# A change to a kernel

A Trainium2 kernel in Tile for eight cores. Each change is traced through the code before it is run; then its result is given, and at the end why.

## The reference

~~~python
import numpy as np
import jax
import jax.numpy as jnp
def _softmax(x, axis=-1):
    return jax.nn.softmax(x, axis=axis)
def _gelu(x):
    return jax.nn.gelu(x, approximate=True)
def _silu(x):
    return jax.nn.silu(x)
def _sigmoid(x):
    return jax.nn.sigmoid(x)
def _layernorm(x, axis=-1, eps=1e-05):
    m = jnp.mean(x, axis=axis, keepdims=True)
    v = jnp.var(x, axis=axis, keepdims=True)
    return (x - m) / jnp.sqrt(v + eps)
def _scatter_add(tgt, idx, src, axis=0):
    return tgt.at[idx].add(src)
def _segment_sum(src, seg, n):
    return jax.ops.segment_sum(src, seg, n)
kernel_name = 'mk_prb_d1_jaxref_r8_2b400a'
def setup_float32(seed: int=0):
    np.random.seed(seed)
    _w = jnp.asarray
    def _L0_attn_setup():
        import jax, jax.numpy as jnp
        import numpy as np
        B, S, D, H, F = (4, 1024, 128, 16, 64)
        DK = D // H
        EPS = 1e-06
        def _heads(x, W, b):
            y = jnp.einsum('bsd,de->bse', x, W) + b
            return y.reshape(x.shape[0], x.shape[1], H, DK).transpose(0, 2, 1, 3)
        key = jax.random.key(0)
        ks = jax.random.split(key, 6)
        scale = 1.0 / np.sqrt(D)
        x = jax.random.normal(ks[0], (B, S, D), dtype=jnp.float32)
        Wq = jax.random.normal(ks[1], (D, D), dtype=jnp.float32) * scale
        Wk = jax.random.normal(ks[2], (D, D), dtype=jnp.float32) * scale
        Wv = jax.random.normal(ks[3], (D, D), dtype=jnp.float32) * scale
        Wo = jax.random.normal(ks[4], (D, D), dtype=jnp.float32) * scale
        rw = jax.random.normal(ks[5], (H, DK, F), dtype=jnp.float32) / np.sqrt(DK)
        zb = jnp.zeros((D,), dtype=jnp.float32)
        return {'x': x, 'Wq': Wq, 'bq': zb, 'Wk': Wk, 'bk': zb, 'Wv': Wv, 'bv': zb, 'Wo': Wo, 'bo': zb, 'rw': rw}
    _L0_attn_in = _L0_attn_setup()
    def _L0_ffn_setup():
        import jax, jax.numpy as jnp
        import numpy as np
        E, H, I = (8, 128, 512)
        B, S = (4, 256)
        key = jax.random.key(0)
        k0, k1, k2, k3 = jax.random.split(key, 4)
        s = 0.02
        return {'hidden_states': jax.random.normal(k0, (B, S, H), dtype=jnp.float32), 'w1': jax.random.normal(k1, (E, H, I), dtype=jnp.float32) * s, 'b1': jnp.zeros((E, I), dtype=jnp.float32), 'w2': jax.random.normal(k2, (E, I, H), dtype=jnp.float32) * s, 'b2': jnp.zeros((E, H), dtype=jnp.float32), 'wr': jax.random.normal(k3, (H, E), dtype=jnp.float32) * s, 'br': jnp.zeros((E,), dtype=jnp.float32)}
    _L0_ffn_in = _L0_ffn_setup()
    _d = {'L0_attn_x': _L0_attn_in['x'], 'L0_attn_Wq': _L0_attn_in['Wq'], 'L0_attn_bq': _L0_attn_in['bq'], 'L0_attn_Wk': _L0_attn_in['Wk'], 'L0_attn_bk': _L0_attn_in['bk'], 'L0_attn_Wv': _L0_attn_in['Wv'], 'L0_attn_bv': _L0_attn_in['bv'], 'L0_attn_Wo': _L0_attn_in['Wo'], 'L0_attn_bo': _L0_attn_in['bo'], 'L0_attn_rw': _L0_attn_in['rw'], 'L0_ffn_w1': _L0_ffn_in['w1'], 'L0_ffn_b1': _L0_ffn_in['b1'], 'L0_ffn_w2': _L0_ffn_in['w2'], 'L0_ffn_b2': _L0_ffn_in['b2'], 'L0_ffn_wr': _L0_ffn_in['wr'], 'L0_ffn_br': _L0_ffn_in['br']}
    _x0 = _d['L0_attn_x']
    _d['L0_attn_x'] = jax.random.normal(jax.random.fold_in(jax.random.key(0), 1), (16, 256, 128), dtype=_x0.dtype)
    del _x0
    return _d
def reference_float32(L0_attn_x, L0_attn_Wq, L0_attn_bq, L0_attn_Wk, L0_attn_bk, L0_attn_Wv, L0_attn_bv, L0_attn_Wo, L0_attn_bo, L0_attn_rw, L0_ffn_w1, L0_ffn_b1, L0_ffn_w2, L0_ffn_b2, L0_ffn_wr, L0_ffn_br):
    def _L0_attn_ref(x, Wq, bq, Wk, bk, Wv, bv, Wo, bo, rw):
        import jax, jax.numpy as jnp
        import numpy as np
        B, S, D, H, F = (4, 1024, 128, 16, 64)
        DK = D // H
        EPS = 1e-06
        def _heads(x, W, b):
            y = jnp.einsum('bsd,de->bse', x, W) + b
            return y.reshape(x.shape[0], x.shape[1], H, DK).transpose(0, 2, 1, 3)
        q = _heads(x, Wq, bq)
        k = _heads(x, Wk, bk)
        v = _heads(x, Wv, bv)
        qp = jax.nn.relu(jnp.einsum('bhsd,hdf->bhsf', q, rw)) + EPS
        kp = jax.nn.relu(jnp.einsum('bhsd,hdf->bhsf', k, rw)) + EPS
        kv = jnp.einsum('bhsf,bhsd->bhfd', kp, v)
        qkv = jnp.einsum('bhsf,bhfd->bhsd', qp, kv)
        norm = jnp.einsum('bhsf,bhf->bhs', qp, kp.sum(axis=2))
        out = qkv / (norm[..., None] + EPS)
        out = out.transpose(0, 2, 1, 3).reshape(x.shape[0], x.shape[1], D)
        return jnp.einsum('bsd,de->bse', out, Wo) + bo
    def _L0_ffn_ref(hidden_states, w1, b1, w2, b2, wr, br):
        import jax, jax.numpy as jnp
        import numpy as np
        E, H, I = (8, 128, 512)
        B, S = (4, 256)
        b, s, h = hidden_states.shape
        x = hidden_states.reshape(-1, h)
        logits = x @ wr + br
        probs = jax.nn.softmax(logits, axis=-1)
        top_p, top_i = jax.lax.top_k(probs, 2)
        gate = top_p[:, 0] / (top_p[:, 0] + top_p[:, 1])
        top1 = top_i[:, 0]
        out = jnp.zeros_like(x)
        n_experts = w1.shape[0]
        for e in range(n_experts):
            hmid = jax.nn.gelu(x @ w1[e] + b1[e], approximate=False)
            hout = hmid @ w2[e] + b2[e]
            mask = top1 == e
            out = out + jnp.where(mask[:, None], hout * gate[:, None], 0.0)
        return out.reshape(b, s, h)
    x = L0_attn_x
    xn = _layernorm(x, axis=-1)
    x = x + _L0_attn_ref(xn, L0_attn_Wq, L0_attn_bq, L0_attn_Wk, L0_attn_bk, L0_attn_Wv, L0_attn_bv, L0_attn_Wo, L0_attn_bo, L0_attn_rw) + _L0_ffn_ref(xn, L0_ffn_w1, L0_ffn_b1, L0_ffn_w2, L0_ffn_b2, L0_ffn_wr, L0_ffn_br)
    return x
_drawn_inputs = setup_float32
def setup_float32(seed=0):
    import zlib
    import numpy as np
    out = dict(_drawn_inputs(seed))
    spreads = {'L0_attn_bq': (0.0, 0.8),
     'L0_attn_bk': (0.0, 0.8),
     'L0_attn_bv': (0.0, 0.1),
     'L0_attn_bo': (0.0, 0.1),
     'L0_ffn_b1': (0.0, 0.636),
     'L0_ffn_b2': (0.0, 0.1),
     'L0_ffn_br': (0.0, 0.1)}
    factors = {}
    for name, (base, spread) in spreads.items():
        noise = np.random.default_rng([zlib.crc32(name.encode()), seed]).standard_normal(out[name].shape)
        drawn = base * np.exp(spread * noise) if base else spread * noise
        out[name] = jnp.asarray(drawn.astype(out[name].dtype))
    for name, factor in factors.items():
        out[name] = (out[name] * factor).astype(out[name].dtype)
    return out
def setup_inputs():
    return {k: jnp.asarray(v).astype(jnp.bfloat16) for k, v in setup_float32(0).items()}
def reference(**inputs):
    out = reference_float32(**{k: v.astype(jnp.float32) for k, v in inputs.items()})
    return jax.tree.map(lambda v: v.astype(jnp.bfloat16), out)
~~~

## The kernel

This version passes the check below.

~~~python
import concourse.bass as bass
import concourse.tile as tile
from concourse import mybir
from concourse.libnrt import ArmIdentity, get_dma_mask_from_physical
F32 = mybir.dt.float32
F16 = mybir.dt.float16
BF = mybir.dt.bfloat16
I32 = mybir.dt.int32
U16 = mybir.dt.uint16
ACTF = mybir.ActivationFunctionType
OP = mybir.AluOpType
AX = mybir.AxisListType
PE, ACT, DVE = mybir.EngineType.PE, mybir.EngineType.Activation, mybir.EngineType.DVE
POOL, SP = mybir.EngineType.Pool, mybir.EngineType.SP
EPS = 1e-6
def input_shard_spec():
    return {"L0_attn_x": (("core_a", "core_b", "hbm"), None, None)}
def kernel(tc, ins, outs):
    nc = tc.nc
    x = ins["L0_attn_x"]
    out = outs[0]
    phys_of = {ArmIdentity(k, n=128).logical: ArmIdentity(k, n=128).pa for k in range(128)}
    with (
        tc.tile_pool(name="w", bufs=1) as wp,
        tc.tile_pool(name="ps", bufs=8, space=bass.MemoryType.PSUM) as pp,
    ):
        def sb(shape, dt, name):
            return wp.tile(shape, dt, name=name)
        def mm(shape=(128, 512), dt=F32, name="mm"):
            return pp.tile(list(shape), dt, name=name, tag="mm")
        order = tc.manual_schedule(engines={PE, ACT, DVE, POOL, SP})
        order.__enter__()
        xs = sb([128, 4, 128], BF, "xs")
        wr = sb([128, 8], BF, "wr")
        rwl = sb([128, 64], BF, "rwl")
        brb = sb([128, 8], BF, "brb")
        bqk = sb([128, 2], BF, "bqk")
        bvb = sb([128, 128], BF, "bvb")
        bob = sb([128, 128], BF, "bob")
        b1p = sb([128, 512], BF, "b1p")
        b2p = sb([128, 128], BF, "b2p")
        ones = sb([128, 128], BF, "ones")
        epst = sb([128, 1], F32, "epst")
        dum = sb([128, 2], F32, "dum")
        nc.vector.memset(epst[:], 1e-5)
        nc.scalar.activation(out=dum[:, 0:1], in_=epst[:], func=ACTF.Sqrt)
        nc.vector.memset(ones[:], 1.0)
        nc.vector.memset(b1p[:], 0.0)
        nc.vector.memset(b2p[:], 0.0)
        w1 = sb([128, 8, 512], BF, "w1")
        w2 = sb([128, 8, 512], BF, "w2")
        W = {k: sb([128, 128], BF, k) for k in ("Wk", "Wq", "Wv", "Wo")}
        def ldw(k):
            nc.sync.dma_start(out=W[k][:], in_=ins["L0_attn_" + k][:, :])
        nc.sync.dma_start(out=xs[:].rearrange("p (b j) d -> p b (j d)", b=2), in_=x.rearrange("b (p j) d -> p b (j d)", p=128))
        def bcast(k, n):
            return ins[k].rearrange("(o d) -> o d", o=1).to_broadcast([128, n])
        def up_w(a, b):
            nc.sync.dma_start(out=w1[:, a:b, :], in_=ins["L0_ffn_w1"][a:b].rearrange("e k i -> k e i"))
        with nc.allow_non_contiguous_dma(reason="bias columns"):
            nc.sync.dma_start(out=wr[:], in_=ins["L0_ffn_wr"][:, :])
            nc.sync.dma_start(out=brb[:], in_=bcast("L0_ffn_br", 8))
            ldw("Wk")
            up_w(0, 2)
            nc.sync.dma_start(out=rwl[:], in_=ins["L0_attn_rw"].rearrange("h k f -> (h k) f"))
            nc.sync.dma_start(out=bqk[:, 1:2], in_=ins["L0_attn_bk"].rearrange("(p o) -> p o", o=1))
            ldw("Wq")
            nc.sync.dma_start(out=bqk[:, 0:1], in_=ins["L0_attn_bq"].rearrange("(p o) -> p o", o=1))
        up_w(2, 4)
        ldw("Wv")
        nc.sync.dma_start(out=b1p[0:8, :], in_=ins["L0_ffn_b1"][:, :])
        up_w(4, 6)
        nc.sync.dma_start(out=b1p[32:40, :], in_=ins["L0_ffn_b1"][:, :])
        nc.sync.dma_start(out=bvb[:], in_=bcast("L0_attn_bv", 128))
        up_w(6, 8)
        nc.sync.dma_start(out=b2p[0:8, :], in_=ins["L0_ffn_b2"][:, :])
        nc.sync.dma_start(out=b2p[32:40, :], in_=ins["L0_ffn_b2"][:, :])
        nc.sync.dma_start(out=bob[:], in_=bcast("L0_attn_bo", 128))
        ldw("Wo")
        for g in range(2):
            nc.sync.dma_start(out=w2[:, g * 4:g * 4 + 4, :].rearrange("p e (c d) -> p e c d", c=4), in_=ins["L0_ffn_w2"][g * 4:g * 4 + 4].rearrange("e (p c) d -> p e c d", p=128))
        w1v = w1[:].rearrange("k e (p c) -> k e c p", c=4)
        w2v = w2[:].rearrange("p e (c d) -> p e c d", c=4)
        b1v = b1p[:].rearrange("k (p c) -> k c p", c=4)
        ltp = sb([128, 4, 128], BF, "ltp")
        nc.vector.memset(ltp[:], 0.0)
        epsm = sb([128, 128], BF, "epsm")
        nc.vector.memset(epsm[:], EPS)
        vaug = sb([128, 4, 16, 9], BF, "vaug")
        nc.vector.memset(vaug[:].rearrange("p c h d -> p (c h) d")[:, :, 8:9], 1.0)
        cm = sb([128, 128], BF, "cm")
        nc.gpsimd.memset(cm[:], -1.0 / 128)
        ident = sb([128, 128], BF, "ident")
        nc.gpsimd.memset(ident[:], 1.0)
        nc.gpsimd.affine_select(out=ident[:], in_=ident[:], pattern=[[-1, 128]], compare_op=OP.is_equal, fill=0.0, base=0, channel_multiplier=1)
        nc.gpsimd.affine_select(out=cm[:], in_=cm[:], pattern=[[-1, 128]], compare_op=OP.not_equal, fill=127.0 / 128, base=0, channel_multiplier=1)
        ec = sb([128, 2, 8], F32, "ec")
        nc.gpsimd.iota(ec[:], pattern=[[1, 2], [1, 8]], base=0, channel_multiplier=0, allow_small_or_imprecise_dtypes=True)
        tri = sb([128, 128], BF, "tri")
        nc.gpsimd.memset(tri[:], 1.0)
        nc.gpsimd.affine_select(out=tri[:], in_=tri[:], pattern=[[1, 128]], compare_op=OP.is_gt, fill=0.0, base=0, channel_multiplier=-1)
        hm = sb([128, 16], BF, "hm")
        nc.gpsimd.memset(hm[:], 1.0)
        nc.gpsimd.affine_select(out=hm[:], in_=hm[:], pattern=[[-8, 16]], compare_op=OP.is_ge, fill=0.0, base=0, channel_multiplier=1)
        nc.gpsimd.affine_select(out=hm[:], in_=hm[:], pattern=[[8, 16]], compare_op=OP.is_ge, fill=0.0, base=7, channel_multiplier=-1)
        m2 = sb([128, 2], F32, "m2")
        nc.gpsimd.memset(m2[:], 1.0)
        nc.gpsimd.affine_select(out=m2[:, 0:1], in_=m2[:, 0:1], pattern=[[0, 1]], compare_op=OP.is_gt, fill=0.0, base=64, channel_multiplier=-1)
        nc.gpsimd.affine_select(out=m2[:, 1:2], in_=m2[:, 1:2], pattern=[[0, 1]], compare_op=OP.is_ge, fill=0.0, base=-64, channel_multiplier=1)
        sgn = sb([128, 1], F32, "sgn")
        nc.gpsimd.memset(sgn[:], 1.0)
        nc.gpsimd.affine_select(out=sgn[:], in_=sgn[:], pattern=[[0, 1]], compare_op=OP.is_ge, fill=-1.0, base=31, channel_multiplier=-1)
        cst = sb([128, 2, 8], BF, "cst")
        nc.gpsimd.memset(cst[:], 4.0)
        nc.gpsimd.memset(cst[:, 0, 0:7], 0.0)
        neg = sb([128, 128], BF, "neg")
        nc.gpsimd.memset(neg[:], -1.0)
        sd = sb([1, 2, 3], F32, "sd")
        nc.gpsimd.memset(sd[:, 0, :], 1.0)
        nc.gpsimd.memset(sd[:, 1, :], -1.0)
        vals = sb([1, 22], I32, "vals")
        vf = sb([1, 22], F32, "vf")
        nc.gpsimd.memset(vf[:, 20:21], 1.0)
        nc.gpsimd.memset(vf[:, 21:22], -1.0)
        iot = sb([128, 512], F16, "iot")
        nc.gpsimd.iota(iot[:], pattern=[[1, 512]], base=0, channel_multiplier=0, allow_small_or_imprecise_dtypes=True)
        h4 = sb([128, 4], BF, "h4")
        nc.gpsimd.tensor_tensor(out=h4[:], in0=hm[:, 0:4], in1=hm[:, 4:8], op=OP.add)
        junk = mm()
        def warm(n):
            for _ in range(n):
                nc.tensor.matmul(junk[:, 0:128], lhsT=ones[:], rhs=ones[:], start=True, stop=True)
        warm(18)
        xTp = mm(dt=BF)
        for c in range(4):
            nc.tensor.transpose(xTp[:, c * 128:(c + 1) * 128], xs[:, c, :], ident[:])
        lpq = mm((128, 5, 8))
        lp, lq = lpq[:, 4, :], lpq[:, 0:4, :]
        nc.tensor.matmul(lp, lhsT=cm[:], rhs=wr[:], start=True, stop=True)
        warm(7)
        wh = sb([128, 8], BF, "wh")
        wl = sb([128, 8], BF, "wl")
        xT = sb([128, 512], BF, "xT")
        nc.scalar.activation(out=xT[:], in_=xTp[:], func=ACTF.Copy)
        st = sb([128, 4, 6], F32, "st")
        mv = sb([128, 4, 2], F32, "mv")
        for c in range(4):
            nc.vector.bn_stats(out=st[:, c, :], in_=xs[:, c, :])
        nc.vector.tensor_copy(out=wh[:], in_=lp)
        for c in range(4):
            nc.vector.bn_aggr(out=mv[:, c, :], in_=st[:, c, :])
            if c == 1:
                nc.vector.tensor_tensor(out=wl[:], in0=lp, in1=wh[:], op=OP.subtract)
        sg = sb([128, 4], F32, "sg")
        rstd = sb([128, 4], F32, "rstd")
        nmr = sb([128, 4], F32, "nmr")
        nc.scalar.activation(out=sg[:], in_=mv[:, :, 1], func=ACTF.Sqrt, bias=epst[:, 0:1])
        nc.scalar.activation(out=dum[:, 1:2], in_=epst[:], func=ACTF.Gelu)
        nc.vector.reciprocal(out=rstd[:], in_=sg[:])
        for c in range(4):
            nc.tensor.matmul(lq[:, c, :], lhsT=xT[:, c * 128:(c + 1) * 128], rhs=wh[:], start=True, stop=False)
            nc.tensor.matmul(lq[:, c, :], lhsT=xT[:, c * 128:(c + 1) * 128], rhs=wl[:], start=False, stop=True)
        xnTp = mm(dt=BF)
        L = sb([128, 4, 8], F32, "L")
        m8 = sb([128, 4, 8], F32, "m8")
        ix = sb([128, 4, 8], U16, "ix")
        M = sb([128, 4, 8], BF, "M")
        for c in range(4):
            nc.vector.scalar_tensor_tensor(out=L[:, c, :], in0=brb[:], scalar=sg[:, c:c + 1], in1=lq[:, c, :], op0=OP.mult, op1=OP.add)
        nc.vector.scalar_tensor_tensor(out=nmr[:], in0=mv[:, :, 0], scalar=-1.0, in1=rstd[:], op0=OP.mult, op1=OP.mult)
        xn = sb([128, 4, 128], BF, "xn")
        for c in (2, 3):
            nc.gpsimd.tensor_scalar(out=xn[:, c, :], in0=xs[:, c, :], scalar1=rstd[:, c:c + 1], scalar2=nmr[:, c:c + 1], op0=OP.mult, op1=OP.add)
        nc.scalar.activation(out=xn[:, 1, :], in_=xs[:, 1, :], func=ACTF.Identity, bias=nmr[:, 1:2], scale=rstd[:, 1:2])
        warm(8)
        warm(3)
        nc.gpsimd.tensor_tensor(out=h4[:], in0=h4[:], in1=hm[:, 8:12], op=OP.add)
        nc.gpsimd.tensor_tensor(out=h4[:], in0=h4[:], in1=hm[:, 12:16], op=OP.add)
        BD = sb([128, 4, 64], BF, "BD")
        nc.gpsimd.tensor_tensor(out=BD[:], in0=rwl[:].unsqueeze(1).to_broadcast([128, 4, 64]), in1=h4[:].unsqueeze(2).to_broadcast([128, 4, 64]), op=OP.mult)
        bd = BD[:].rearrange("p h f -> p (h f)")
        for c in range(4):
            nc.vector.max(out=m8[:, c, :], in_=L[:, c, :])
        for c in range(4):
            nc.vector.max_index(out=ix[:, c, :], in_max=m8[:, c, :], in_values=L[:, c, :])
        nc.vector.tensor_scalar(out=xn[:, 0, :], in0=xs[:, 0, :], scalar1=rstd[:, 0:1], scalar2=nmr[:, 0:1], op0=OP.mult, op1=OP.add)
        nc.vector.tensor_tensor(out=ltp[:].rearrange("p c (a e) -> p c a e", a=4)[:, :, 0:2, 0:8], in0=ix[:, :, 0:1].unsqueeze(3).to_broadcast([128, 4, 2, 8]), in1=ec[:].unsqueeze(1).to_broadcast([128, 4, 2, 8]), op=OP.is_lt)
        nc.vector.tensor_tensor(out=M[:], in0=ix[:, :, 0:1].to_broadcast([128, 4, 8]), in1=ec[:, 0, :].unsqueeze(1).to_broadcast([128, 4, 8]), op=OP.is_equal)
        xnT = sb([128, 512], BF, "xnT")
        g = sb([128, 4], F32, "g")
        nc.vector.tensor_tensor(out=g[:], in0=m8[:, :, 0], in1=m8[:, :, 1], op=OP.subtract)
        nc.vector.tensor_tensor(out=g[:], in0=g[:], in1=rstd[:], op=OP.mult)
        tg = sb([128, 4], BF, "tg")
        gs = sb([128, 4], F32, "gs")
        qT = sb([128, 512], BF, "qT")
        kT = sb([128, 512], BF, "kT")
        kp = sb([128, 4, 1024], BF, "kp")
        qp = sb([128, 8, 512], BF, "qp")
        kvb = sb([128, 2, 8, 2, 9], BF, "kvb")
        att = sb([128, 4, 16, 8], BF, "att")
        va = vaug[:].rearrange("p c h d -> p c (h d)")
        def proj(t, wn, i):
            p = mm()
            nc.tensor.matmul(p[:], lhsT=W[wn][:], rhs=xnT[:], start=True, stop=True)
            nc.scalar.activation(out=t[:], in_=p[:], func=ACTF.Identity, bias=bqk[:, i:i + 1])
        def vproj():
            p = mm()
            for c in range(4):
                nc.tensor.matmul(p[:, c * 128:(c + 1) * 128], lhsT=xnT[:, c * 128:(c + 1) * 128], rhs=W["Wv"][:], start=True, stop=True)
            return lambda: nc.vector.tensor_tensor(out=vaug[:, :, :, 0:8], in0=p[:].rearrange("p (c h d) -> p c h d", c=4, d=8), in1=bvb[:].rearrange("p (h d) -> p h d", d=8).unsqueeze(1).to_broadcast([128, 4, 16, 8]), op=OP.add)
        def relu(o, i, act, eps):
            if act:
                nc.scalar.activation(out=o, in_=i, func=ACTF.Relu)
            else:
                nc.vector.tensor_scalar(out=o, in0=i, scalar1=0.0, scalar2=EPS if eps else None, op0=OP.max, op1=OP.add if eps else OP.bypass)
        def kfeat(b, on):
            ps = [mm((128, 2, 256)) for _ in range(4)]
            for c in range(2):
                for r in range(4):
                    t = (2 * b + c) * 128
                    nc.tensor.matmul(ps[r][:, c, :], lhsT=kT[32 * r:32 * r + 32, t:t + 128], rhs=bd[32 * r:32 * r + 32, :], start=True, stop=True, skip_group_check=True)
            assert on in ("dada", "adad")
            kplain.append(on.index("a"))
            return [lambda r=r: relu(kp[:, 2 * b:2 * b + 2, r * 256:(r + 1) * 256], ps[r][:], on[r] == "a", True) for r in range(4)]
        plain, kplain = [], []
        def qfeat(k, on):
            ps = [mm() for _ in range(4)]
            for r in range(4):
                nc.tensor.matmul(ps[r][:], lhsT=bd[32 * r:32 * r + 32, k * 128:(k + 1) * 128], rhs=qT[32 * r:32 * r + 32, :], start=True, stop=True)
            assert on in ("dada", "adad")
            plain.append((k, on.index("a")))
            return [lambda r=r: relu(qp[:, 2 * r + k, :], ps[r][:], on[r] == "a", True) for r in range(4)]
        def run(fs):
            for f in fs:
                f()
        def kvmat(b):
            kvp = mm((128, 144))
            r = kplain[b]
            for c in (2 * b, 2 * b + 1):
                nc.tensor.matmul(kvp[:].rearrange("p (r d) -> p r d", d=36)[:, r::2, :], lhsT=epsm[:], rhs=va[:, c, :].rearrange("p (r d) -> p r d", d=36)[:, r::2, :], start=(c == 2 * b), stop=False, skip_group_check=True)
            for c in (2 * b, 2 * b + 1):
                for j in range(8):
                    nc.tensor.matmul(kvp[:, j * 18:(j + 1) * 18], lhsT=kp[:, c, j * 128:(j + 1) * 128], rhs=va[:, c, j * 18:(j + 1) * 18], start=False, stop=(j == 7 and c == 2 * b + 1), skip_group_check=True)
            nc.vector.tensor_tensor(out=kvb[:, b], in0=kvp[:].rearrange("p (j t d) -> p j t d", t=2, d=9), in1=m2[:].unsqueeze(1).unsqueeze(3).to_broadcast([128, 8, 2, 9]), op=OP.mult)
        def qkv(b):
            kb = kvb[:, b].rearrange("p j t d -> p (j t d)")
            op_ = mm((128, 2, 144))
            kp4, op4 = kb.rearrange("p (r k d) -> p r k d", k=2, d=18), op_[:].rearrange("p c (r k d) -> p c r k d", k=2, d=18)
            for cc in range(2):
                for n, (k, r) in enumerate(plain):
                    nc.tensor.matmul(op4[:, cc, r::2, k, :], lhsT=epsm[:], rhs=kp4[:, r::2, k, :], start=(cc == 0 and n == 0), stop=False, skip_group_check=True)
                c = 2 * b + cc
                for j in range(8):
                    nc.tensor.matmul(op_[:, cc, j * 18:(j + 1) * 18], lhsT=qp[:, j, c * 128:(c + 1) * 128], rhs=kb[:, j * 18:(j + 1) * 18], start=False, stop=True, skip_group_check=True)
            o4 = op_[:].rearrange("p c (h d) -> p c h d", d=9)
            rn = sb([128, 2, 16], F32, f"rn{b}")
            return [
                lambda: nc.vector.tensor_scalar_add(out=rn[:], in0=o4[:, :, :, 8], scalar1=EPS),
                lambda: nc.vector.reciprocal(out=rn[:], in_=rn[:]),
                lambda: nc.vector.tensor_tensor(out=att[:, 2 * b:2 * b + 2], in0=o4[:, :, :, 0:8], in1=rn[:].unsqueeze(3).to_broadcast([128, 2, 16, 8]), op=OP.mult),
            ]
        def xtr(*cs):
            for c in cs:
                nc.tensor.transpose(xnTp[:, c * 128:(c + 1) * 128], xn[:, c, :], ident[:])
        xtr(2, 0, 3, 1)
        nc.scalar.activation(out=xnT[:], in_=xnTp[:], func=ACTF.Copy)
        nc.scalar.activation(out=tg[:], in_=g[:], func=ACTF.Tanh, scale=0.5)
        q = mm((128, 64))
        qv = q[:, 0:32].rearrange("p (c e) -> p c e", e=8)
        for c in range(4):
            nc.tensor.matmul(qv, lhsT=ones[:, 0:128], rhs=ltp[:, c, 0:8].unsqueeze(1).to_broadcast([128, 4, 8]), start=(c == 0), stop=False, skip_group_check=True)
        for c in range(3):
            nc.tensor.matmul(qv[:, c + 1:4, :], lhsT=ones[:, 0:128], rhs=M[:, c, :].unsqueeze(1).to_broadcast([128, 3 - c, 8]), start=False, stop=False, skip_group_check=True)
        nc.tensor.matmul(qv, lhsT=tri[:], rhs=M[:], start=False, stop=True, skip_group_check=True)
        tqt = mm((128, 28))
        tq = tqt[:, 0:16].rearrange("p (a b) -> p a b", a=2)
        nc.tensor.matmul(tq, lhsT=ones[:], rhs=cst[:], start=True, stop=False, skip_group_check=True)
        for c in range(4):
            nc.tensor.matmul(tq[:, 0, 0:7], lhsT=ones[:], rhs=ltp[:, c, 1:8], start=False, stop=False, skip_group_check=True)
            nc.tensor.matmul(tq[:, 1, 0:7], lhsT=neg[:], rhs=ltp[:, c, 7:0:-1], start=False, stop=(c == 3), skip_group_check=True)
            nc.tensor.matmul(tqt[:, 16:17], lhsT=ltp[:, c, :], rhs=ones[:, 0:1], start=False, stop=(c == 3), skip_group_check=True)
        mq = sb([128, 4, 8], F32, "mq")
        nc.vector.tensor_tensor(out=mq[:], in0=qv, in1=M[:], op=OP.mult)
        pos = sb([128, 4], F32, "pos")
        nc.vector.tensor_reduce(out=pos[:], in_=mq[:], axis=AX.X, op=OP.add)
        P = sb([128, 4, 512], BF, "P")
        T = sb([1, 2, 8], F32, "T")
        ends = sb([1, 2], I32, "ends")
        z = sb([1, 2, 8], F32, "z")
        zt = sb([1, 2, 8], F32, "zt")
        thr = sb([128, 1], F32, "thr")
        inn, outr = T[:, :, 0:3], T[:, :, 1:4]
        some = sb([1, 2, 3], F32, "some")
        om = sb([1, 2, 3], F32, "om")
        two = sb([1, 2, 3], F32, "two")
        df = sb([1, 2, 3], F32, "df")
        ti = sb([1, 2, 3], F32, "ti")
        vv = lambda k: vf[:, 6 * k:6 * k + 6].rearrange("o (a b) -> o a b", a=2)
        def slots(c):
            nc.vector.tensor_scalar(out=P[:, c, :], in0=iot[:], scalar1=pos[:, c:c + 1], scalar2=None, op0=OP.is_equal)
        nc.vector.tensor_copy(out=T[:], in_=tq[0:1])
        nc.vector.tensor_copy(out=thr[:], in_=tqt[:, 16:17])
        slots(0)
        nc.vector.tensor_tensor(out=some[:], in0=outr, in1=inn, op=OP.is_gt)
        nc.vector.scalar_tensor_tensor(out=df[:], in0=inn, scalar=2.0, in1=outr, op0=OP.mult, op1=OP.subtract)
        slots(1)
        nc.vector.scalar_tensor_tensor(out=two[:], in0=df[:], scalar=0.0, in1=some[:], op0=OP.is_ge, op1=OP.mult)
        nc.gpsimd.tensor_scalar(out=z[:], in0=T[:], scalar1=0.0, scalar2=None, op0=OP.is_equal)
        nc.gpsimd.tensor_tensor(out=vv(2), in0=inn, in1=sd[:], op=OP.mult)
        nc.gpsimd.tensor_scalar(out=om[:], in0=outr, scalar1=1.0, scalar2=None, op0=OP.max)
        nc.gpsimd.tensor_tensor(out=ti[:], in0=two[:], in1=inn, op=OP.mult)
        nc.gpsimd.tensor_scalar(out=vv(1), in0=two[:], scalar1=1.0, scalar2=None, op0=OP.add)
        nc.gpsimd.tensor_tensor(out=vv(0), in0=om[:], in1=ti[:], op=OP.subtract)
        nc.vector.scalar_tensor_tensor(out=zt[:], in0=z[:], scalar=1000.0, in1=T[:], op0=OP.mult, op1=OP.add)
        slots(2)
        nc.vector.tensor_reduce(out=vf[:, 18:20], in_=zt[:], axis=AX.X, op=OP.min)
        with nc.allow_low_precision(reason="a count of at most 7"):
            nc.vector.tensor_reduce(out=ends[:], in_=z[:], axis=AX.X, op=OP.add)
        slots(3)
        nc.gpsimd.tensor_copy(out=vals[:], in_=vf[:])
        oh = sb([128, 512], BF, "oh")
        nc.vector.tensor_scalar(out=oh[:], in0=iot[:], scalar1=thr[:, 0:1], scalar2=sgn[:, 0:1], op0=OP.is_ge, op1=OP.mult)
        xsp = [mm((128, 256)) for _ in range(2)]
        xsT = sb([128, 512], BF, "xsT")
        def scatter(c):
            for s in range(2):
                nc.tensor.matmul(xsp[s][:], lhsT=xn[:, c, :], rhs=P[:, c, s * 256:(s + 1) * 256], start=(c == 0), stop=(c == 3))
        def gates(c):
            for k in range(4):
                nc.tensor.matmul(q[:, 32 + k:33 + k], lhsT=P[:, c, k * 128:(k + 1) * 128], rhs=tg[:, c:c + 1], start=(c == 0 and k == 0), stop=(c == 3), skip_group_check=True)
        warm(4)
        proj(kT, "Wk", 1)
        proj(qT, "Wq", 0)
        scatter(0)
        gates(0)
        vadd = vproj()
        scatter(1)
        gates(1)
        scatter(2)
        gates(2)
        scatter(3)
        kf = kfeat(0, "adad")
        gates(3)
        nc.vector.tensor_copy(out=xsT[:, 0:256], in_=xsp[0][:])
        nc.scalar.activation(out=xsT[:, 256:512], in_=xsp[1][:], func=ACTF.Copy)
        run(kf)
        vadd()
        nc.vector.tensor_scalar(out=gs[:], in0=q[:, 32:36], scalar1=0.5, scalar2=0.5, op0=OP.mult, op1=OP.add)
        why = "clamped to the window by the max and min above"
        _, fe = nc.values_load_multi_w_load_instructions(ends[0:1, 0:2], engines=[POOL], min_val=0, max_val=7, skip_runtime_bounds_check_because=why)
        wf1 = sb([128, 2, 512], BF, "wf1")
        wf2 = sb([128, 2, 512], BF, "wf2")
        for s in range(2):
            nc.gpsimd.tensor_copy(out=wf1[:, s, :], in_=w1[:, bass.ds(fe[s] if s == 0 else 7 - fe[s], 1), :].squeeze(1))
        for s in range(2):
            nc.gpsimd.tensor_copy(out=wf2[:, s, :], in_=w2[:, bass.ds(fe[s] if s == 0 else 7 - fe[s], 1), :].squeeze(1))
        wf1v = wf1[:].rearrange("k e (p c) -> k e c p", c=4)
        wf2v = wf2[:].rearrange("p e (c d) -> p e c d", c=4)
        xb = sb([128, 4, 128], F32, "xb")
        nc.gpsimd.tensor_tensor(out=xb[:], in0=xs[:], in1=bob[:].unsqueeze(1).to_broadcast([128, 4, 128]), op=OP.add)
        gath = sb([128, 8, 512], BF, "gath")
        nc.gpsimd.memset(gath[:, 0, 0:2], 0.0)
        regs = [nc.tensor.shape_register(i) for i in range(8)]
        passes = [(3, 2, 0), (2, 1, 0), (1, 0, 0), (4, 5, 1), (5, 4, 1), (6, 3, 1), ("f", 6, 0), ("f", 7, 1)]
        def windows():
            _, nv = nc.values_load_multi_w_load_instructions(vals[0:1, :], engines=[PE], min_val=-512, max_val=512, skip_runtime_bounds_check_because=why)
            one, mone = nv[20], nv[21]
            d = lambda i: [(mone if i // 3 else one, nv[i]), (nv[12 + i], nv[6 + i]), (one, one), (one, one)]
            f = lambda i: [(mone if i else one, nv[18 + i]), (one, one), (one, one), (one, one)]
            nc.tensor.move_shape(regs[0:4], [d(i) for i in range(4)])
            nc.tensor.move_shape(regs[4:8], [d(4), d(5), f(0), f(1)])
        windows()
        def win(a, i, side):
            return (a[:, ::-1] if side else a).shape_from_register(regs[i])
        PT = sb([128, 16, 128], BF, "PT")
        nc.sync.dma_start_transpose(out=PT[:], in_=P[:].rearrange("p c s -> p (c s)"))
        h = sb([128, 4, 512], BF, "h")
        def up(c):
            p = mm()
            for (e, i, side) in passes:
                lw = wf1v[:, side, c, :] if e == "f" else w1v[:, e, c, :]
                nc.tensor.matmul(win(p[:], i, side), lhsT=lw, rhs=win(xsT[:], i, side), start=True, stop=False, skip_group_check=True)
                nc.tensor.matmul(win(p[:], i, side), lhsT=b1v[:, c, :], rhs=win(oh[:], i, side), start=False, stop=True, skip_group_check=True)
            return lambda: nc.scalar.activation(out=h[:, c, :], in_=p[:], func=ACTF.Gelu)
        gl = up(0)
        kf = kfeat(1, "dada")
        gl()
        run(kf)
        gl = up(1)
        gl()
        kvmat(0)
        run(qfeat(0, "dada"))
        gl = up(2)
        gl()
        run(qfeat(1, "dada"))
        kvmat(1)
        gl = up(3)
        gl()
        n0 = qkv(0)
        n1 = qkv(1)
        run([n0[0], n0[1], n1[0], n0[2], n1[1], n1[2]])
        yp = mm()
        attT = sb([128, 512], BF, "attT")
        for (e, i, side) in passes:
            for c in range(4):
                lw = wf2v[:, side, c, :] if e == "f" else w2v[:, e, c, :]
                nc.tensor.matmul(win(yp[:], i, side), lhsT=lw, rhs=win(h[:, c, :], i, side), start=(c == 0), stop=(c == 3), skip_group_check=True)
        yT = sb([128, 512], BF, "yT")
        for s in range(2):
            nc.scalar.activation(out=yT[:, s * 256:(s + 1) * 256], in_=yp[:, s * 256:(s + 1) * 256], func=ACTF.Copy)
        atp = mm(dt=BF)
        for c in range(4):
            nc.tensor.transpose(atp[:, c * 128:(c + 1) * 128], att[:, c].rearrange("p h d -> p (h d)"), ident[:])
        nc.vector.tensor_copy(out=attT[:], in_=atp[:])
        ys = sb([128, 4, 128], BF, "ys")
        ysp = [mm((128, 128)) for _ in range(4)]
        for k in range(4):
            nc.tensor.matmul(ysp[k][:], lhsT=oh[:, k * 128:(k + 1) * 128], rhs=b2p[:], start=True, stop=False)
        for k in range(4):
            nc.tensor.matmul(ysp[k][:], lhsT=yT[:, k * 128:(k + 1) * 128], rhs=ident[:], start=False, stop=True)
        for k in range(4):
            if k % 2:
                nc.vector.tensor_scalar(out=ys[:, k, :], in0=ysp[k][:], scalar1=gs[:, k:k + 1], scalar2=None, op0=OP.mult)
            else:
                nc.scalar.activation(out=ys[:, k, :], in_=ysp[k][:], func=ACTF.Copy, scale=gs[:, k:k + 1])
        acc = [mm((128, 256)), mm((128, 128)), mm((128, 128))]
        at = [acc[0][:, 0:128], acc[0][:, 128:256], acc[1][:], acc[2][:]]
        for c in range(4):
            nc.tensor.matmul(at[c], lhsT=attT[:, c * 128:(c + 1) * 128], rhs=W["Wo"][:], start=(c != 1), stop=False, skip_group_check=True)
        fin = [sb([128, 2, 128], BF, f"fin{b}") for b in range(2)]
        for n, cs in enumerate(((0, 1), (2,), (3,))):
            for k in range(4):
                for c in cs:
                    nc.tensor.matmul(at[c], lhsT=PT[:, c * 4 + k, :], rhs=ys[:, k, :], start=False, stop=(k == 3), skip_group_check=True)
            a, b = cs[0], cs[-1] + 1
            nc.vector.tensor_tensor(out=fin[a // 2][:, a % 2:a % 2 + b - a, :], in0=acc[n][:].rearrange("p (c d) -> p c d", d=128), in1=xb[:, a:b, :], op=OP.add)
        order.__exit__(None, None, None)
        f2 = [f[:].rearrange("p c d -> p (c d)") for f in fin]
        ov = out.rearrange("(r b) (p j) d -> p r b (j d)", b=2, p=128)
        with tc.collective(replica_groups=[list(range(8))], shared_outs=[gath[:]], sems=4) as cc:
            for arm in tc.SwitchCoreId([POOL, SP], n=128):
                r = arm.logical % 8
                dst = phys_of[arm.logical - r]
                def lanes(k):
                    return get_dma_mask_from_physical(phys_of[arm.logical - r + k].phys, dst.phys)
                if r:
                    for b in range(2):
                        cc.remote_dma(gath[:, r, b * 256:(b + 1) * 256], f2[b], remote_sem=cc.sems[r // 4 * 2 + b], pid=dst.pnc, routing_id=dst.rid, dma_engine_mask=lanes(r))
                else:
                    for b in range(2):
                        nc.sync.dma_start(out=ov[:, 0, b], in_=f2[b])
                    cc.wait_entry_barrier(synchronizes=[gath[:]])
                    for b in range(2):
                        for half in range(2):
                            k0, k1 = max(1, 4 * half), 4 * half + 4
                            got = gath[:, k0:k1, b * 256:(b + 1) * 256]
                            cc.wait_inc(cc.sems[2 * half + b], sum(bin(lanes(k)).count("1") for k in range(k0, k1)), acquire=[got])
                            nc.sync.dma_start(out=ov[:, k0:k1, b], in_=got)
~~~

## The check

Each version is built for the chip and then run in the instruction-level simulator with its race detector on. The run must end, and the outputs must be finite and agree with the reference within bounds. A version can fail by a data race, a semaphore race, a deadlock, NaN or inf, wrong values, a read of memory that it has not written, or a refusal by the build. The simulator fills memory that was never written with NaN and refuses most reads of bytes that still belong to an earlier tile. Tile gives a tile its slot at its first write; tiles of one tag take their slots in the order in which the code first writes them, while other ready work may be reordered; a deadlock over slots is found when the kernel is built. The race detector takes semaphore waits and drains, with what follows from them, as order. Queue order serves between TensorE's matmuls and transposes, except in the row-tile case below; on another engine it does not order a compute instruction's write after an earlier compute instruction's read, whatever the distance. It also counts as data races, when nothing orders them, two engines on one PSUM bank and 32-partition quadrant, reads included; two matmuls from different row tiles of one tiling mode into one bank and quadrant; and two Pool instructions in which different Q7 cores both read or both write the same 16 partitions, the cores being counted from each operand's start partition. A wait on an engine's compute instruction covers its earlier compute instructions. Most reads of SBUF or PSUM bytes last written under another tensor's name are refused, padding included.

## Change 1, to the kernel above

~~~diff
--- before.py
+++ after.py
@@ -149,24 +149,23 @@
         nc.vector.tensor_copy(out=wh[:], in_=lp)
         for c in range(4):
             nc.vector.bn_aggr(out=mv[:, c, :], in_=st[:, c, :])
-            if c == 1:
-                nc.vector.tensor_tensor(out=wl[:], in0=lp, in1=wh[:], op=OP.subtract)
+        nc.vector.tensor_tensor(out=wl[:], in0=lp, in1=wh[:], op=OP.subtract)
         sg = sb([128, 4], F32, "sg")
+        L = sb([128, 4, 8], F32, "L")
         rstd = sb([128, 4], F32, "rstd")
         nmr = sb([128, 4], F32, "nmr")
         nc.scalar.activation(out=sg[:], in_=mv[:, :, 1], func=ACTF.Sqrt, bias=epst[:, 0:1])
         nc.scalar.activation(out=dum[:, 1:2], in_=epst[:], func=ACTF.Gelu)
+        nc.vector.tensor_tensor(out=L[:], in0=brb[:].unsqueeze(1).to_broadcast([128, 4, 8]), in1=sg[:].unsqueeze(2).to_broadcast([128, 4, 8]), op=OP.mult)
         nc.vector.reciprocal(out=rstd[:], in_=sg[:])
         for c in range(4):
             nc.tensor.matmul(lq[:, c, :], lhsT=xT[:, c * 128:(c + 1) * 128], rhs=wh[:], start=True, stop=False)
             nc.tensor.matmul(lq[:, c, :], lhsT=xT[:, c * 128:(c + 1) * 128], rhs=wl[:], start=False, stop=True)
         xnTp = mm(dt=BF)
-        L = sb([128, 4, 8], F32, "L")
         m8 = sb([128, 4, 8], F32, "m8")
         ix = sb([128, 4, 8], U16, "ix")
         M = sb([128, 4, 8], BF, "M")
-        for c in range(4):
-            nc.vector.scalar_tensor_tensor(out=L[:, c, :], in0=brb[:], scalar=sg[:, c:c + 1], in1=lq[:, c, :], op0=OP.mult, op1=OP.add)
+        nc.vector.tensor_tensor(out=L[:], in0=L[:], in1=lq, op=OP.add)
         nc.vector.scalar_tensor_tensor(out=nmr[:], in0=mv[:, :, 0], scalar=-1.0, in1=rstd[:], op0=OP.mult, op1=OP.mult)
         xn = sb([128, 4, 128], BF, "xn")
         for c in (2, 3):
@@ -262,9 +261,7 @@
         def xtr(*cs):
             for c in cs:
                 nc.tensor.transpose(xnTp[:, c * 128:(c + 1) * 128], xn[:, c, :], ident[:])
-        xtr(2, 0, 3, 1)
-        nc.scalar.activation(out=xnT[:], in_=xnTp[:], func=ACTF.Copy)
-        nc.scalar.activation(out=tg[:], in_=g[:], func=ACTF.Tanh, scale=0.5)
+        xtr(2, 0, 3)
         q = mm((128, 64))
         qv = q[:, 0:32].rearrange("p (c e) -> p c e", e=8)
         for c in range(4):
@@ -272,6 +269,9 @@
         for c in range(3):
             nc.tensor.matmul(qv[:, c + 1:4, :], lhsT=ones[:, 0:128], rhs=M[:, c, :].unsqueeze(1).to_broadcast([128, 3 - c, 8]), start=False, stop=False, skip_group_check=True)
         nc.tensor.matmul(qv, lhsT=tri[:], rhs=M[:], start=False, stop=True, skip_group_check=True)
+        xtr(1)
+        nc.scalar.activation(out=xnT[:], in_=xnTp[:], func=ACTF.Copy)
+        nc.scalar.activation(out=tg[:], in_=g[:], func=ACTF.Tanh, scale=0.5)
         tqt = mm((128, 28))
         tq = tqt[:, 0:16].rearrange("p (a b) -> p a b", a=2)
         nc.tensor.matmul(tq, lhsT=ones[:], rhs=cst[:], start=True, stop=False, skip_group_check=True)
~~~

### Trace

1. The diff, in order.
   - Hunk 1a: the `wl` subtract moves from after `bn_aggr` c=1 to after c=3. It reads `lp` (PSUM tile `lpq`) and `wh`.
   - Hunk 1b: `L` is created earlier. A DVE `tensor_tensor` writes `L` = `brb` × `sg` over [128,4,8].
   - Hunk 1c: four `scalar_tensor_tensor` calls become one in-place `L` = `L` + `lq`.
   - Hunk 2: `xtr(2, 0, 3, 1)` becomes `xtr(2, 0, 3)`. The ACT copy to `xnT` and the `tg` Tanh leave that place.
   - Hunk 3: `xtr(1)`, the copy and the Tanh come back after the `tri` matmul into `qv`. Tag `mm` is involved through `xnTp`, `q` and `tqt`.

2. `wl`: does its later place let the `lq` matmuls disturb `lp`? `lp` is `lpq[:, 4, :]`, fp32 columns 32 to 39; `lq` is columns 0 to 31 of the same bank. The first `lq` matmul, `rhs=wh[:], start=True`, still stands after `wl` in the code. Its operands need only `wh` and `xT`, but it is a PE write into a bank DVE reads for `wl`. Tile orders same-bank accesses of two engines within one tensor, so it waits for `wl`. `start=True` clears bits and not data, and `lp` has been read by then. The step after also needs `wl`, whose sources `lp` and `wh` exist before the loop.

3. `L` product, shapes and legality. `brb[:].unsqueeze(1).to_broadcast([128, 4, 8])` repeats 8 bf16 values four times. `sg[:].unsqueeze(2)` repeats each fp32 value eight times. For c=0, e=0 it gives brb[0]·sg[0]; for c=2, e=5, brb[5]·sg[2]; for c=3, e=7, brb[7]·sg[3]. Both inputs are SBUF tensors starting at partition 0, so the different-quadrant hazard does not apply, and the output is fp32 SBUF. `brb` arrives by the DMA near the top and `sg` from the ACT Sqrt; both writers precede the read in code, so Tile emits waits.

4. Can DVE stall for ever at that product? It waits for ACT's Sqrt, which waits for `mv` from the four `bn_aggr`, all earlier on DVE. ACT's earlier `xT` copy waits for the transposes of `xs`, which need only DMA, `ident` and PE. `reciprocal` had the same `sg` wait, so no cycle forms.

5. The sum: `in0=L[:], in1=lq`. `lq` is `lpq[:, 0:4, :]`, already an access pattern of [128,4,8], 32 contiguous fp32 words. One PSUM tensor input is within VectorE's limit as the Trainium skill's PSUM page gives it. Input and output of `L` name the same addresses element by element. Is the product landed when read? The skill's Vector page warns that the DRAIN does not make same-engine read-after-write safe; Tile tracks the `L` dependency and emits the semaphore, and `reciprocal` also sits between. All eight `lq` matmuls precede the sum, each column group complete: start with `wh`, stop with `wl`, for c=0 through c=3.

6. Do values move? The old form was (brb·sg)+lq in one instruction with fp32 compute; the new stores the product as fp32 and adds. Any difference is at most last-bit rounding, so argmax and gate change only on near ties. The four `max` calls read `L[:, c, :]`, all slices now written by one instruction. `nmr` is untouched.

7. Transposes split by the `q` group. First writes for tag `mm`: `junk`, `xTp`, `lpq`, `xnTp`, `q`, `tqt`. `xtr(2, …)` still writes `xnTp` before `q`, so the slot order holds; six tiles fit eight slots at this point. Does a transpose's bit clearing hurt the open `qv` group? `xnTp` and `q` are separate tiles in separate banks, and `qv` has already had its last matmul before `xtr(1)`.

8. Missing-column question: is `xnTp[:, 128:256]` written before the ACT copy? `xtr(1)` stands directly before the copy, so columns 256, 0, 384 and then 128 are all written. PE waits for `M` and `ltp` from DVE before `xtr(1)`; DVE's path to `M` runs through `max`, `max_index` and `xn[:, 0, :]`, none waiting on `xnT` or `tg`. ACT has nothing between old and new places that PE or DVE needs. `proj` reads `xnT` and `gates` reads `tg` later still.

9. Weighing. The riskiest new access is the in-place `L` sum over the `lpq` bank; the matmuls printed before it and Tile's tracked dependencies order it. No slot, bank, shape or write gap remains. The forecast is a pass, with the residual risk in a near-tie routing change.

Verdict before the run: it passes the check (chance of passing: 92 in 100).

### Result

The version passed the check.

## Why change 1 passed

A near version gave wrong values:

~~~text
AssertionError: relative error 1.172524e-01 > 2e-2
assert 0.11725238417737743 < 0.02
~~~

From that version to this one:

~~~diff
--- before.py
+++ after.py
@@ -166,4 +166,5 @@
         ix = sb([128, 4, 8], U16, "ix")
         M = sb([128, 4, 8], BF, "M")
+        nc.vector.tensor_tensor(out=L[:], in0=L[:], in1=lq, op=OP.add)
         nc.vector.scalar_tensor_tensor(out=nmr[:], in0=mv[:, :, 0], scalar=-1.0, in1=rstd[:], op0=OP.mult, op1=OP.mult)
         xn = sb([128, 4, 128], BF, "xn")
@@ -178,5 +179,4 @@
         nc.gpsimd.tensor_tensor(out=BD[:], in0=rwl[:].unsqueeze(1).to_broadcast([128, 4, 64]), in1=h4[:].unsqueeze(2).to_broadcast([128, 4, 64]), op=OP.mult)
         bd = BD[:].rearrange("p h f -> p (h f)")
-        nc.vector.tensor_tensor(out=L[:], in0=L[:], in1=brb[:].unsqueeze(1).to_broadcast([128, 4, 8]), op=OP.add)
         for c in range(4):
             nc.vector.max(out=m8[:, c, :], in_=L[:, c, :])
~~~

The easiest place to break was `L`. The change splits the four `scalar_tensor_tensor` calls into one product and one sum, and only the sum brings in `lq`, the product of the centred tokens with `wr`. The line that keeps it right is `nc.vector.tensor_tensor(out=L[:], in0=L[:], in1=lq, op=OP.add)`. The product already holds `brb`·`sg`, so with `lq` added `L` equals the old `brb*sg + lq`.

The near version lacks that line. It has instead, after `bd`, an add whose second input is `brb[:].unsqueeze(1).to_broadcast([128, 4, 8])`. Its `L` is `brb`·`sg` + `brb`, so the bias enters twice and the centred x·wr product never enters. `max`, `max_index`, `M`, `ltp` and `g` all take from that `L`, so expert choice and gate no longer depend on the router's logits. Every value stays finite, which fits the message: relative error 0.117 against 2e-2.

The rule comes from the code: each term of the replaced expression must reach `L` exactly once before `max` reads it. The sum is also legal: the Trainium skill's PSUM page allows a VectorE instruction one tensor input from PSUM, and `lq` is the only one. The moved `xtr(1)` still stands before the `xnT` copy.

The trace in hindsight. The forecast was right, by the right cause. Step 5 decided it, with step 6: the sum reads `lq` after all eight matmuls, and the result is the old (brb·sg)+lq. Recounted: `lp` occupies fp32 columns 32 to 39, `lq` 32 words, and six `mm` tiles are first written up to `tqt`, against eight slots. The pass shows, for these inputs, that any near-tie routing change from rounding the product separately, the doubt in step 9, stays within the bounds. It also shows no race, in the simulator, in the `lpq` bank or the split transposes; no chip run is shown.

To carry over. When a fused multiply-add is split into a product and an in-place sum, list the terms of the old expression and check that each enters the result exactly once before its first reader, by the operand named on each line.
